# A change to a kernel

A Trainium2 kernel in raw Bass. Each change is traced through the code before it is run; then its result is given, and at the end why.

## The inputs

From the reference program:

~~~python
kernel_name = 'mk_vit_tower_d1_tok_img1024_r4_5d6909'
~~~

The reference program's inputs, by name, type and shape:

~~~text
x: float32 [16, 3, 96, 96]
L0_tok_W: float32 [768, 256]
L0_tok_b: float32 [256]
L0_tok_class_token: float32 [1, 1, 256]
L0_tok_pos_emb: float32 [1, 37, 256]
L0_attn_w_qkv: float32 [256, 768]
L0_attn_w_o: float32 [256, 256]
L0_ffn_w_queries: float32 [256, 256]
L0_ffn_keys: float32 [4, 128, 2, 32]
L0_ffn_down_embed: float32 [4096, 256]
L0_ffn_up_embed: float32 [4096, 256]
L0_ffn_w_gate: float32 [512, 256]
L0_ffn_w_up: float32 [512, 256]
L0_ffn_w_down: float32 [256, 512]
~~~

## The kernel

This version passes the check below. Parts that the changes do not touch are left out, as marked.

~~~python
import concourse.bass as bass
from concourse import mybir
from contextlib import ExitStack
F32 = mybir.dt.float32
F16 = mybir.dt.float16
F32R = mybir.dt.float32r
BF16 = mybir.dt.bfloat16
U32 = mybir.dt.uint32
ALU = mybir.AluOpType
ACT = mybir.ActivationFunctionType
AX = mybir.AxisListType
B, CIN, IMG, PATCH = 16, 3, 96, 16
SIDE = IMG // PATCH
D = 256
S = SIDE * SIDE + 1
T = B * S
KC_TOK = CIN * PATCH * PATCH // 128
DC = D // 128
H, DK = 16, 16
HP = 128 // DK
PER = 111 // S
GROUPS = [(b, min(PER, B - b)) for b in range(0, B, PER)]
ROWS = PER * S
PAIRS = H // 2
FH, NK, FN, TOPK = 4, 128, 32, 8
SLOTS = FH * TOPK
E = 4096
EX = E // NK
INTER = 512
IC = INTER // 128
Q = 4
TQ = T // Q
TQP = 160
TT = 32
TILES = TQP // TT
TP = Q * TQP
BANK = 512
HALF = T // 2
ACT_HEADS = (1, 4, 7)
SEGS = [4, 4, 6, 6, 12]
ROUND = 8
RING = 4
EPS = 1e-5
WSCALE = float(2 ** 14)
NEG = -1e30
C_ID = 0
C_COS = C_ID + 128
C_SIN = C_COS + S
C_CAUSAL = C_SIN + S
C_HEAD = C_CAUSAL + S
C_PAR = C_HEAD + HP
C_IOTA = C_PAR + 2 * DK
C_ALL = C_IOTA + 128
def valid(j):
    return min(TT, TQ - j * TT)
def vit_tower(nc, x, w_tok, b_tok, cls_tok, pos, w_qkv, w_o, w_queries, keys, down_e, up_e,
              w_gate, w_up, w_down, consts, out):
    ctx = ExitStack()
    with ctx:
        def sb(name, shape, dt=F32):
            return ctx.enter_context(nc.sbuf_tensor(name, shape, dt))
        def sem(name):
            return ctx.enter_context(nc.semaphore(name))
        con = sb("con", [128, C_ALL])
        ident = con[:, C_ID:C_ID + 128]
# ... lines 66 to 71 left out
        A = late[:, 0:slot_a_words].bitcast(F16).rearrange("p (i a q x t) -> p i a q x t", i=RING, a=2, q=Q, x=EX)
        w_at = [0]
        def late_part(*dims):
            width = dims[0] * dims[1]
            w_at[0] += width
            return late[:, w_at[0] - width:w_at[0]].rearrange("p (a b) -> p a b", a=dims[0])
# ... lines 78 to 93 left out
        big = sb("big", [128, EX * T])
        sil = big[:, :].rearrange("p (e t) -> p e t", e=EX)
        at = 0
        def part(width):
            nonlocal at
            at += width
            assert at <= EX * T
            return big[:, at - width:at]
# ... lines 102 to 108 left out
        slots = sb("slots", [128, slot_words])
        slots_h = slots[:, :].bitcast(F16)
        R = slots_h[:, 0:RING * ROUND * 128].rearrange("p (i y t) -> p i y t", i=RING, y=128)
        nat = slots[:, 0:14 * D].rearrange("p (a n) -> p a n", n=D)
        wq_nat, gate_nat, up_nat = nat[:, 0:2, :], nat[:, 2:6, :], nat[:, 6:10, :]
        down_nat = slots[:, 10 * D:14 * D].rearrange("p (a n) -> p a n", a=2)
        hn_nat = slots[:, 0:DC * T].rearrange("p (k t) -> p k t", k=DC)
        ue_flat = ue[:, :, :].rearrange("p e n -> p (e n)")
        qpad = ue_flat[:, 0:2 * B * ROWS].rearrange("p (a b r) -> p a b r", a=2, b=B)
        vblk = ue_flat[:, 2 * B * ROWS:2 * B * ROWS + B * D].rearrange("p (b c) -> p b c", b=B)
        x_re = ue_flat[:, 2 * B * ROWS:2 * B * ROWS + CIN * PATCH * IMG].rearrange(
            "p (c w n) -> p c w n", c=CIN, w=SIDE)
        xnT = actT[:, :, :].rearrange("p c t -> p (c t)")[:, 0:DC * T].rearrange("p (k t) -> p k t", k=DC)
        wqkv = part(DC * 3 * D).rearrange("p (k n) -> p k n", k=DC)
        wsw = part(DC * 2 * D).rearrange("p (k n) -> p k n", k=DC)
        wo = part(DC * D).rearrange("p (k n) -> p k n", k=DC)
        posful = part(D)
        addend = part(D)
        h = part(len(GROUPS) * D).rearrange("p (g n) -> p g n", n=D)
        keys_nat = part(FH * 2 * FN).rearrange("p (a h n) -> p a h n", h=FH, a=2)
        pr = part(2 * H * S).rearrange("p (g h s) -> p g h s", g=2, h=H)
        pT = part(2 * PAIRS * ROWS).rearrange("p (g c r) -> p g c r", g=2, c=PAIRS)
        vT = big[:, at - 2 * (H * S + PAIRS * ROWS):at - 2 * (H * S + PAIRS * ROWS) + 2 * DC * T].rearrange(
            "p (k b two s) -> p k b two s", k=DC, b=B, two=2)
        oT = part(2 * 2 * ROWS).rearrange("p (g a r) -> p g a r", g=2, a=2)
        xn = sb("xn", [128, 2, D])
        stats = sb("stats", [128, 6])
        mv = sb("mv", [128, 2])
        rs = sb("rs", [128, 4])
        red = sb("red", [128, 3, H])
# ... lines 139 to 157 left out
        rot = qT[:, :, 0:T]
        kT = sg[:, :]
        ps = ctx.enter_context(nc.psum_tensor("ps", [128, 8, 512], F32))
        def flat(bank, width):
            return ps[:, bank:bank + 2, :].rearrange("p a c -> p (a c)")[:, 0:width]
        h_dram = nc.dram_tensor("h_scratch", (T, D), F32, kind="Internal").ap()
        ld_con, ld_wtok, ld_pos, ld_bias = sem("ld_con"), sem("ld_wtok"), sem("ld_pos"), sem("ld_bias")
        ld_x = [sem(f"ld_x{c}") for c in range(CIN)]
        ld_qkv, ld_wo, ld_nat, ld_ue = sem("ld_qkv"), sem("ld_wo"), sem("ld_nat"), sem("ld_ue")
        ld_de = [sem("ld_de0"), sem("ld_de1")]
        ld_res, st_h = sem("ld_res"), sem("st_h")
        st_out = [sem("st_out0"), sem("st_out1")]
        dve_chain, act_chain, pool_chain = sem("dve_chain"), sem("act_chain"), sem("pool_chain")
        s_const, s_zero = sem("s_const"), sem("s_zero")
        pe_nat, act_nat, re_dve, re_act = sem("pe_nat"), sem("act_nat"), sem("re_dve"), sem("re_act")
        pe_patch, patch_dve, patch_act = sem("pe_patch"), sem("patch_dve"), sem("patch_act")
        pe_emb, xn_ready, pe_xn, xnT_ready = sem("pe_emb"), sem("xn_ready"), sem("pe_xn"), sem("xnT_ready")
        sw_ready, pe_qk, rope_done, kT_ready, kexp_dve, kexp_act = (
            sem("sw_ready"), sem("pe_qk"), sem("rope_done"), sem("kT_ready"), sem("kexp_dve"), sem("kexp_act"))
        pe_vT, vT_ready, pe_v, v_ready = sem("pe_vT"), sem("vT_ready"), sem("pe_v"), sem("v_ready")
        pe_sc, sc_sub, exp_done, prob_ready = sem("pe_sc"), sem("sc_sub"), sem("exp_done"), sem("prob_ready")
        pe_pT, pT_ready, pe_o, oT_ready, pe_wo = (
            sem("pe_pT"), sem("pT_ready"), sem("pe_o"), sem("oT_ready"), sem("pe_wo"))
        hn_ready, pe_hn, hn_nat_ready, hnT_ready, h_ready = (
            sem("hn_ready"), sem("pe_hn"), sem("hn_nat_ready"), sem("hnT_ready"), sem("h_ready"))
# ... lines 183 to 185 left out
        split_ready, hn_hi_ready, hn_lo_ready = sem("split_ready"), sem("hn_hi_ready"), sem("hn_lo_ready")
        pe_deT, deT_ready, pe_s, sil_ready = sem("pe_deT"), sem("deT_ready"), sem("pe_s"), sem("sil_ready")
        lg_ready, lg_exp, slots_ready = sem("lg_ready"), sem("lg_exp"), sem("slots_ready")
        pe_p, g_ready, pe_out, fin_ready = sem("pe_p"), sem("g_ready"), sem("pe_out"), sem("fin_ready")
        NG = len(GROUPS)
        NG_BANKS = 6
        def load_pixels(queue, c):
            queue.dma_start(x_sb[0:SIDE * B, c].rearrange("p a w -> p (a w)"),
                            x[:, c, :, :].rearrange("b (r a) w -> r b (a w)", r=SIDE)).then_inc(ld_x[c], 16)
        block = ctx.enter_context(nc.Block())
        @block.sync
        def _(sp):
            for c in (0, 2):
                load_pixels(sp, c)
            sp.dma_start(posful[0:ROWS, :], pos[0:1, :, :].broadcast_to([PER, S, D])).then_inc(ld_pos, 16)
            sp.dma_start(addend[0:ROWS, :], b_tok.rearrange("(a n) -> a n", a=1).broadcast_to([ROWS, D])
                         ).then_inc(ld_bias, 16)
            sp.wait_ge(ld_bias, 16)
            sp.dma_start(addend[0:ROWS:S, :], cls_tok[0, :, :].broadcast_to([PER, D])).then_inc(ld_pos, 16)
            sp.dma_start(wqkv[:, :, :], w_qkv.rearrange("(k p) n -> p k n", p=128)).then_inc(ld_qkv, 16)
            sp.dma_start(wq_nat, w_queries.rearrange("(a p) n -> p a n", p=128)).then_inc(ld_nat, 16)
            sp.dma_start(gate_nat, w_gate.rearrange("(a p) n -> p a n", p=128)).then_inc(ld_nat, 16)
            sp.dma_start(up_nat, w_up.rearrange("(a p) n -> p a n", p=128)).then_inc(ld_nat, 16)
            sp.dma_start(down_nat, w_down.rearrange("(a p) n -> p a n", p=128)).then_inc(ld_nat, 16)
            for p in range(2):
                sp.dma_start(keys_nat[:, p], keys[:, :, p, :].rearrange("h k n -> k h n")).then_inc(ld_nat, 16)
            sp.dma_start(wo[:, :, :], w_o.rearrange("(k p) n -> p k n", p=128)).then_inc(ld_wo, 16)
            for gi, (b0, n) in enumerate(GROUPS):
                sp.wait_ge(h_ready, gi + 1)
                sp.dma_start(h_dram[b0 * S:(b0 + n) * S, :], h[0:n * S, gi, :]).then_inc(st_h, 16)
            sp.wait_ge(pe_wo, NG)
            up_v = up_e.rearrange("(e p) n -> p e n", p=128)
            for c in range(4):
                w = EX // 4
                sp.dma_start(ue[:, c * w:(c + 1) * w, :], up_v[:, c * w:(c + 1) * w, :]).then_inc(ld_ue, 16)
            sp.wait_ge(st_h, 16 * NG)
            sp.wait_ge(pe_s, EX)
            for j in range(TILES):
                v = valid(j)
                for g in range(Q):
                    t0 = g * TQ + j * TT
                    sp.dma_start(resid[g * v:(g + 1) * v, j, :], h_dram[t0:t0 + v, :]).then_inc(ld_res, 16)
            for j in range(TILES):
                v = valid(j)
                sp.wait_ge(fin_ready, j + 1)
                for g in range(Q):
                    t0 = g * TQ + j * TT
                    sp.dma_start(out[t0:t0 + v, :], fin[g * v:(g + 1) * v, j % 2, :]).then_inc(st_out[j % 2], 16)
            for i in range(2):
                sp.wait_ge(st_out[i], 16 * Q * len(range(i, TILES, 2)))
        @block.gpsimd
        def _(pool):
            nc.gpsimd.memset(patchT.rearrange("p k (b s) -> p k b s", s=S)[:, :, :, 0:1], 0.0).then_inc(s_zero, 1)
            nc.gpsimd.memset(qpad, 0.0).then_inc(s_zero, 1)
            nc.gpsimd.memset(keysBD[:, :, :, :], 0.0).then_inc(s_zero, 1)
            nc.gpsimd.memset(hnT[:, :, 4 * 128:TP], 0.0).then_inc(s_zero, 1)
            pool.wait_ge(ld_qkv, 16)
            for k in range(DC):
                pair = wqkv[:, k, 0:2 * D].rearrange("p (c two) -> p c two", two=2)
                twin = wsw[:, k, :].rearrange("p (c two) -> p c two", two=2)
                nc.gpsimd.tensor_scalar(twin[:, :, 0], pair[:, :, 1], -1.0, None, ALU.mult).then_inc(sw_ready, 1)
                nc.gpsimd.tensor_copy(twin[:, :, 1], pair[:, :, 0]).then_inc(sw_ready, 1)
            for e2 in range(EX // 2 + 1):
                if e2 < EX // 2:
                    if e2 >= 2:
                        pool.wait_ge(split_ready, 2 * (e2 - 1))
                    pool.dma_start(de[:, e2 % 2, :, :],
                                   down_e[e2 * 256:(e2 + 1) * 256, :].rearrange("(a p) n -> p a n", p=128)
                                   ).then_inc(ld_de[e2 % 2], 16)
                if e2 == EX // 2 - 1:
                    pool.wait_ge(pe_sim, 2 * TILES)
                    pool.wait_ge(pe_gu, IC)
                    nc.gpsimd.memset(late[:, 0:slot_a_words], 0.0).then_inc(s_zero, 1)
                if e2 >= 1:
                    i = e2 - 1
                    pool.wait_ge(ld_de[i % 2], 16 * (i // 2 + 1))
                    if i >= 2:
                        pool.wait_ge(pe_deT, 2 * (i - 1))
                    nc.gpsimd.tensor_copy(de_hi[:, i % 2], de[:, i % 2]).then_inc(split_ready, 1)
                    pool.wait_ge(split_ready, 2 * i + 1)
                    nc.gpsimd.tensor_tensor(de_lo[:, i % 2], de[:, i % 2], de_hi[:, i % 2].bitcast(F32),
                                            ALU.subtract).then_inc(split_ready, 1)
        @block.scalar
        def _(act):
            act.dma_start(con[:, :], consts[:, :]).then_inc(ld_con, 16)
            load_pixels(act, 1)
            act.dma_start(wtok[:, :, :], w_tok.rearrange("(k p) n -> p k n", p=128)).then_inc(ld_wtok, 16)
            act.wait_ge(ld_con, 16)
            nc.scalar.copy(ident_h[:, :], ident).then_inc(s_const, 1)
            nc.scalar.copy(ident_r[:, :], ident).then_inc(s_const, 1)
            nc.scalar.copy(causal_h[:, :], con[:, C_CAUSAL:C_CAUSAL + S]).then_inc(s_const, 1)
            act.wait_ge(ld_x[CIN - 1], 16)
            for w in range(SIDE):
                nc.scalar.copy(x_re[0:SIDE * B, CIN - 1, w, :].rearrange("p (r n) -> p r n", r=PATCH),
                               x_sb[0:SIDE * B, CIN - 1, :, w * PATCH:(w + 1) * PATCH]).then_inc(re_act, 1)
            act.wait_ge(s_zero, 1)
            for u in range(1, 2 * KC_TOK, 2):
                act.wait_ge(pe_patch, u + 1)
                kc, half = divmod(u, 2)
                dst = patchT[:, kc, :].rearrange("p (b s) -> p b s", s=S)[:, :, 1:]
                dst = dst.rearrange("p b (r c) -> p c r b", c=SIDE)[:, 3 * half:3 * half + 3]
                nc.scalar.copy(dst, ps[:, u % 4, 0:3 * SIDE * B].rearrange("p (c r b) -> p c r b", c=3, b=B)
                               ).then_inc(patch_act, 1)
            nc.scalar.copy(iota_rep[:, :, :], con[:, C_IOTA:C_IOTA + 128].unsqueeze(2).broadcast_to([128, 128, ROUND])
                           ).then_inc(s_const, 1)
            for gi, (b0, n) in enumerate(GROUPS):
                act.wait_ge(pe_xn, gi + 1)
                r = n * S
                nc.scalar.copy(xnT[:, :, b0 * S:b0 * S + r],
                               ps[:, 6 + gi % 2, 0:2 * r].rearrange("p (k t) -> p k t", k=2)).then_inc(xnT_ready, 1)
            for u in range(8):
                act.wait_ge(pe_nat, u + 1)
                src = ps[:, u % 2, :].rearrange("p (a b) -> p a b", a=4)
                if u == 0:
                    dst = wqT[:, :, :].rearrange("p k (a b) -> p (k a) b", a=2)
                elif u < 3:
                    dst = gateT[:, u - 1, :].rearrange("p (a b) -> p a b", a=4)
                elif u < 5:
# ... lines 304 to 308 left out
                if dst is not None:
                    nc.scalar.copy(dst, src).then_inc(act_nat, 1)
                else:
                    act.wait_ge(s_zero, 3)
                    for hh in range(FH):
                        nc.scalar.copy(keysBD[32 * hh:32 * hh + 32, :, hh, :],
                                       ps[32 * hh:32 * hh + 32, u % 2, 0:256].rearrange("p (a b) -> p a b", a=2)
                                       ).then_inc(act_nat, 1)
            for a in range(2):
                act.wait_ge(kT_ready, a + 1)
                for hh in ACT_HEADS:
                    nc.scalar.mul(kexp[:, a, :, hh, :], kT.rearrange("p (b s) -> p b s", s=S),
                                  con[:, C_HEAD + hh:C_HEAD + hh + 1]).then_inc(kexp_act, 1)
            for c in range(DC):
                act.wait_ge(pe_vT, c + 1)
                src = ps[:, 4 * c:4 * c + 2, 0:HALF].rearrange("p a (b s) -> p a b s", s=S)
                for i in range(2):
                    nc.scalar.copy(vT[:, c, :, i, :].rearrange("p (a b) s -> p a b s", a=2), src
                                   ).then_inc(vT_ready, 1)
            def exponentials(gi):
                r = GROUPS[gi][1] * S
                act.wait_ge(sc_sub, gi + 1)
                nc.scalar.activation(pr[0:r, gi % 2], pr[0:r, gi % 2], ACT.Exp,
                                     scale=DK ** -0.5).then_inc(exp_done, 1)
            def hn_copy(gi):
                b0, n = GROUPS[gi]
                r = n * S
                act.wait_ge(pe_hn, gi + 1)
                nc.scalar.copy(hn_nat[:, :, b0 * S:b0 * S + r],
                               ps[:, 7, 0:2 * r].rearrange("p (k t) -> p k t", k=2)).then_inc(hn_nat_ready, 1)
            exponentials(0)
            exponentials(1)
            for gi, (b0, n) in enumerate(GROUPS):
                r = n * S
                act.wait_ge(pe_pT, gi + 1)
                if gi >= 2:
                    act.wait_ge(pe_o, gi - 1)
                nc.scalar.copy(pT[0:2 * S, gi % 2, :, 0:r].rearrange("p (a c) r -> p a c r", a=2),
                               ps[0:2 * S, 2:4, 0:4 * r].rearrange("p a (c r) -> p a c r", c=4)
                               ).then_inc(pT_ready, 1)
                act.wait_ge(pe_o, gi + 1)
                if gi >= 2:
                    act.wait_ge(pe_wo, gi - 1)
                nc.scalar.copy(oT[:, gi % 2, :, 0:r],
                               ps[:, 4, 0:256].rearrange("p (a r) -> p a r", a=2)[:, :, 0:r]).then_inc(oT_ready, 1)
# ... lines 354 to 357 left out
            hn_copy(NG - 1)
            act.wait_ge(s_zero, 4)
            act.wait_ge(hn_nat_ready, NG)
            for j in range(TILES):
                v = valid(j)
                nc.scalar.copy(hnT[:, :, j * 128:(j + 1) * 128].rearrange("p k (q t) -> p k q t", q=Q)[:, :, :, 0:v],
                               hn_nat.rearrange("p k (q t) -> p k q t", q=Q)[:, :, :, j * TT:j * TT + v]
                               ).then_inc(hnT_ready, 1)
            act.wait_ge(hnT_ready, TILES)
            nc.scalar.copy(hn_hi[:, :, :], hnT[:, :, :]).then_inc(hn_hi_ready, 1)
            for p in range(2):
                act.wait_ge(pe_q, p + 1)
                nc.scalar.copy(qT[:, p, :], flat(2 * p, TP)).then_inc(qT_ready, 1)
            def deT_copy(e):
                act.wait_ge(pe_deT, e + 1)
                if e >= 3:
                    act.wait_ge(pe_s, e - 2)
                nc.scalar.copy(deT[:, e % 3], ps[:, e % 2, :].bitcast(F32R)
                               .rearrange("p (i k y) -> p i k y", i=2, k=DC)).then_inc(deT_ready, 1)
            e = 0
            deT_copy(0)
            deT_copy(1)
            act.wait_ge(st_h, 16 * NG)
            for j, seg in enumerate(SEGS):
                for i in range(seg):
                    if j == TILES - 1 and i == 5:
                        act.wait_ge(lg_ready, TILES)
                        nc.scalar.activation(ex[:, :, :, :], ex[:, :, :, :], ACT.Exp).then_inc(lg_exp, 1)
                    if e + 2 < EX:
                        deT_copy(e + 2)
                    act.wait_ge(pe_s, e + 1)
                    nc.scalar.activation(sil[:, e, :], flat(2 + 2 * (e % 2), T), ACT.Silu).then_inc(sil_ready, 1)
                    e += 1
                if j < IC:
                    act.wait_ge(pe_gate, j + 1)
                    if j >= 1:
                        act.wait_ge(gu_done, j)
                    nc.scalar.activation(sg[:, :], flat(2, T), ACT.Silu).then_inc(gate_act, 1)
        @block.vector
        def _(dve):
            counts, newest = {}, []
            def chain(ins, then=dve_chain):
                counts[then] = counts.get(then, 0) + 1
                ins.then_inc(then, 1)
                newest[:] = [(then, counts[then])]
            def behind():
                dve.wait_ge(*newest[0])
            def norm(rows, src, dst, then):
                behind()
                chain(nc.vector.bn_stats(stats[0:rows, :], src))
                behind()
                chain(nc.vector.bn_aggr(mv[0:rows, :], stats[0:rows, :]))
                behind()
                v, nhalf, y, a = (rs[0:rows, i:i + 1] for i in range(4))
                bits = rs[:, :].bitcast(mybir.dt.int32)
                chain(nc.vector.tensor_scalar(v, mv[0:rows, 1:2], EPS, None, ALU.add))
                behind()
                chain(nc.vector.tensor_scalar(nhalf, v, -0.5, None, ALU.mult))
                chain(nc.vector.tensor_scalar(bits[0:rows, 3:4], bits[0:rows, 0:1], 1, None,
                                              ALU.logical_shift_right))
                behind()
                chain(nc.vector.tensor_scalar(bits[0:rows, 2:3], bits[0:rows, 3:4], -1.0, float(0x5f3759df),
                                              ALU.mult, ALU.add))
                for _ in range(3):
                    behind()
                    chain(nc.vector.scalar_tensor_tensor(a, y, nhalf, y, ALU.mult, ALU.mult))
                    behind()
                    chain(nc.vector.scalar_tensor_tensor(y, a, 1.5, y, ALU.add, ALU.mult))
                behind()
                chain(nc.vector.tensor_scalar(dst, src, mv[0:rows, 0:1], y,
                                              ALU.subtract, ALU.mult), then)
            for c in range(CIN - 1):
                dve.wait_ge(ld_x[c], 16)
                for w in range(SIDE):
                    chain(nc.vector.tensor_copy(x_re[0:SIDE * B, c, w, :].rearrange("p (r n) -> p r n", r=PATCH),
                                                x_sb[0:SIDE * B, c, :, w * PATCH:(w + 1) * PATCH]), re_dve)
            dve.wait_ge(ld_pos, 16 * 2)
            chain(nc.vector.tensor_tensor(posful[0:ROWS, :], posful[0:ROWS, :], addend[0:ROWS, :], ALU.add))
            dve.wait_ge(s_zero, 1)
            for u in range(0, 2 * KC_TOK, 2):
                dve.wait_ge(pe_patch, u + 1)
                kc = u // 2
                dst = patchT[:, kc, :].rearrange("p (b s) -> p b s", s=S)[:, :, 1:]
                dst = dst.rearrange("p b (r c) -> p c r b", c=SIDE)[:, 0:3]
                chain(nc.vector.tensor_copy(dst, ps[:, u % 4, 0:3 * SIDE * B]
                                            .rearrange("p (c r b) -> p c r b", c=3, b=B)), patch_dve)
            for gi, (b0, n) in enumerate(GROUPS):
                r = n * S
                dve.wait_ge(pe_emb, gi + 1)
                behind()
                chain(nc.vector.tensor_tensor(h[0:r, gi, :], ps[0:r, (4 + gi) % NG_BANKS, 0:D], posful[0:r, :], ALU.add))
                if gi >= 2:
                    dve.wait_ge(pe_xn, gi - 1)
                norm(r, h[0:r, gi, :], xn[0:r, gi % 2, :], xn_ready)
            cosb = con[:, C_COS:C_COS + S].unsqueeze(1).unsqueeze(1).broadcast_to([128, 2, B // 2, S])
            sinb = con[:, C_SIN:C_SIN + S].unsqueeze(1).unsqueeze(1).broadcast_to([128, 2, B // 2, S])
            for u in range(4):
                half = u % 2
                dve.wait_ge(pe_qk, u + 1)
                k0 = 4 * (u % 2)
                plain = ps[:, k0:k0 + 2, 0:HALF].rearrange("p a (b s) -> p a b s", s=S)
# ... lines 459 to 465 left out
                if u >= 2:
                    if u == 2:
                        dve.wait_ge(s_zero, 2)
                    nb = B - B % PER
                    v = [rot[:, i, 0:nb * S].rearrange("p (g i s) -> p g i s", i=PER, s=S) for i in (0, 1)]
                    base = qpad[:, half, 0:nb, :].rearrange("p (g i) r -> p g i r", i=PER)
                    for i in range(PER):
                        chain(nc.vector.tensor_tensor(base[:, :, i, i * S:(i + 1) * S], v[0][:, :, i, :],
                                                      v[1][:, :, i, :], ALU.add))
                    chain(nc.vector.tensor_tensor(qpad[:, half, nb:B, 0:S],
                                                  rot[:, 0, nb * S:].rearrange("p (b s) -> p b s", s=S),
                                                  rot[:, 1, nb * S:].rearrange("p (b s) -> p b s", s=S), ALU.add))
                else:
                    if half == 1:
                        dve.wait_ge(kexp_act, len(ACT_HEADS))
                    chain(nc.vector.tensor_tensor(kT, rot[:, 0, :], rot[:, 1, :], ALU.add), kT_ready)
                    behind()
                    for hh in range(HP):
                        if hh in ACT_HEADS:
                            continue
                        chain(nc.vector.tensor_scalar(kexp[:, half, :, hh, :], kT.rearrange("p (b s) -> p b s", s=S),
                                                      con[:, C_HEAD + hh:C_HEAD + hh + 1], None, ALU.mult), kexp_dve)
            par = con[0:2 * S, C_PAR:C_PAR + 2 * DK].unsqueeze(1).broadcast_to([2 * S, 2 * PAIRS, 2 * DK])
            for u in range(B // 2):
                dve.wait_ge(pe_v, u + 1)
                chain(nc.vector.tensor_tensor(
                    vblk[0:2 * S, 2 * u:2 * u + 2, :].rearrange("p b (c d) -> p (b c) d", d=2 * DK),
                    ps[0:2 * S, u % 4, :].rearrange("p (c d) -> p c d", d=2 * DK), par, ALU.mult), v_ready)
            def softmax_front(gi):
                r = GROUPS[gi][1] * S
                dve.wait_ge(pe_sc, gi + 1)
                if gi >= 2:
                    dve.wait_ge(pe_pT, gi - 1)
                sc = ps[0:r, 0:2, 0:HALF].rearrange("p a (h s) -> p a h s", s=S)
                behind()
                chain(nc.vector.tensor_reduce(red[0:r, 0, :].rearrange("p (a h) -> p a h", a=2), sc, AX.X, ALU.max))
                behind()
                chain(nc.vector.tensor_tensor(pr[0:r, gi % 2].rearrange("p (a h) s -> p a h s", a=2), sc,
                                              red[0:r, 0, :].rearrange("p (a h) -> p a h", a=2).unsqueeze(3)
                                              .broadcast_to([r, 2, HP, S]), ALU.subtract), sc_sub)
            def softmax_back(gi):
                r = GROUPS[gi][1] * S
                dve.wait_ge(exp_done, gi + 1)
                behind()
                chain(nc.vector.tensor_reduce(red[0:r, 1, :], pr[0:r, gi % 2], AX.X, ALU.add))
                behind()
                chain(nc.vector.reciprocal(red[0:r, 2, :], red[0:r, 1, :]))
                behind()
                chain(nc.vector.tensor_tensor(pr[0:r, gi % 2], pr[0:r, gi % 2],
                                              red[0:r, 2, :].unsqueeze(2).broadcast_to([r, H, S]), ALU.mult),
                      prob_ready)
            def hidden(gi):
                r = GROUPS[gi][1] * S
                dve.wait_ge(pe_wo, gi + 1)
                behind()
                chain(nc.vector.tensor_tensor(h[0:r, gi, :], ps[0:r, 5 + gi % 2, 0:D], h[0:r, gi, :], ALU.add), h_ready)
                if gi >= 2:
                    dve.wait_ge(pe_hn, gi - 1)
                norm(r, h[0:r, gi, :], xn[0:r, gi % 2, :], hn_ready)
            softmax_front(0)
            softmax_front(1)
            softmax_back(0)
            for gi in range(1, NG):
                softmax_back(gi)
                if gi + 1 < NG:
                    softmax_front(gi + 1)
                hidden(gi - 1)
            hidden(NG - 1)
            dve.wait_ge(hn_hi_ready, 1)
            chain(nc.vector.tensor_tensor(hn_lo[:, :, :], hnT[:, :, :], hn_hi[:, :, :].bitcast(F32), ALU.subtract),
                  hn_lo_ready)
            iota8 = con[:, C_IOTA:C_IOTA + TOPK]
            rounds = [(j, t0, min(ROUND, valid(j) - t0)) for j in range(TILES) for t0 in range(0, valid(j), ROUND)]
            def build_slots(i):
                j, t0, w = rounds[i]
                if i == 0:
                    dve.wait_ge(s_zero, 5)
                if i >= RING:
                    dve.wait_ge(pe_p, i - RING + 1)
                s_i = i % RING
                behind()
# ... lines 547 to 559 left out
            for j in range(TILES):
                for p in range(2):
                    dve.wait_ge(pe_sim, 2 * j + p + 1)
                    simv = ps[:, 6 + p, :].rearrange("p (h k) -> p h k", h=FH)
                    behind()
# ... lines 565 to 608 left out
                if j < IC:
                    dve.wait_ge(gate_act, j + 1)
                    dve.wait_ge(pe_gu, j + 1)
                    chain(nc.vector.scalar_tensor_tensor(actT[:, j, :], sg[:, :], WSCALE, flat(4, T), ALU.mult,
                                                         ALU.mult), gu_done)
            dve.wait_ge(lg_exp, 1)
            exf = ex[:, :, :, :].rearrange("p j h k -> p (j h) k")
            denf = den[:, :, :].rearrange("p j h -> p (j h)")
# ... lines 617 to 631 left out
            for i in range(RING):
                build_slots(i)
            dve.wait_ge(sil_ready, EX)
            n_p = 0
            def finish(j):
                v = valid(j)
                dve.wait_ge(pe_out, j + 1)
                if j == 0:
                    dve.wait_ge(ld_res, 16 * Q * TILES)
                if j >= 2:
                    dve.wait_ge(st_out[j % 2], 16 * Q * (j // 2))
                chain(nc.vector.scalar_tensor_tensor(fin[0:Q * v, j % 2, :], ps[0:Q * v, 4 + j % 2, 0:D],
                                                     1.0 / WSCALE, resid[0:Q * v, j, :], ALU.mult, ALU.add),
                      fin_ready)
            for i, (j, t0, w) in enumerate(rounds):
                dve.wait_ge(pe_p, i + 1)
                pv = flat(2 * (i % 2), Q * EX * w).rearrange("p (t q e) -> p q e t", e=EX, q=Q)
                dst = sil[:, :, j * 128:j * 128 + Q * valid(j)].rearrange("p e (q t) -> p q e t", q=Q)
# ... lines 650 to 661 left out
        def _(pe):
# ... lines 663 to 680 left out
            pe.wait_ge(ld_wtok, 16)
            def rows_T(gi, ready, bank, done):
                r = GROUPS[gi][1] * S
                pe.wait_ge(ready, gi + 1)
                for k in range(DC):
                    last = tr(ps[:, bank, k * r:(k + 1) * r], xn[0:r, gi % 2, k * 128:(k + 1) * 128],
                              ident[0:r, 0:r])
                last.then_inc(done, 1)
            for gi, (b0, n) in enumerate(GROUPS):
                r = n * S
                for k in range(KC_TOK):
                    last = mm(ps[0:r, (4 + gi) % NG_BANKS, 0:D], patchT[:, k, b0 * S:b0 * S + r], wtok[:, k, :],
                              start=(k == 0), stop=(k == KC_TOK - 1))
                last.then_inc(pe_emb, 1)
                if gi >= 1:
                    if gi >= 3:
                        pe.wait_ge(xnT_ready, gi - 2)
                    rows_T(gi - 1, xn_ready, 6 + (gi - 1) % 2, pe_xn)
            pe.wait_ge(xnT_ready, NG - 2)
            rows_T(NG - 1, xn_ready, 6 + (NG - 1) % 2, pe_xn)
            pe.wait_ge(ld_nat, 16 * 6)
            blocks = []
            blocks.append([wq_nat[:, a, k * 128:(k + 1) * 128] for k in range(2) for a in range(2)])
            for src in (gate_nat, up_nat):
                for k in range(2):
                    blocks.append([src[:, a, k * 128:(k + 1) * 128] for a in range(4)])
            for k2 in range(2):
                blocks.append([down_nat[:, a, k * 128:(k + 1) * 128] for k in (2 * k2, 2 * k2 + 1) for a in range(2)])
            blocks.append([keys_nat[:, p].rearrange("p h n -> p (h n)") for p in range(2)])
            for u, bl in enumerate(blocks):
                if u >= 2:
                    pe.wait_ge(act_nat, u - 1)
                for i, src in enumerate(bl):
                    last = tr(ps[:, u % 2, i * 128:(i + 1) * 128], src, ident)
                last.then_inc(pe_nat, 3 if u == len(blocks) - 1 else 1)
            pe.wait_ge(xnT_ready, NG)
            pe.wait_ge(sw_ready, 2 * DC)
            pe.wait_ge(act_nat, 7 + FH)
            for u in range(4):
                if u >= 2:
                    pe.wait_ge(rope_done, u - 1)
                for i, w in enumerate((wqkv, wsw)):
                    for a in range(2):
                        for k in range(DC):
                            c = (u + 2) % 4
                            last = mm(ps[:, 4 * (u % 2) + 2 * i + a, 0:HALF], w[:, k, c * 128:(c + 1) * 128],
                                      xnT[:, k, a * HALF:(a + 1) * HALF], start=(k == 0), stop=(k == DC - 1))
                last.then_inc(pe_qk, 1)
            for c in range(DC):
                pe.wait_ge(rope_done, 3 + c)
                for a in range(2):
                    for k in range(DC):
                        last = mm(ps[:, 4 * c + a, 0:HALF], wqkv[:, k, 2 * D + c * 128:2 * D + (c + 1) * 128],
                                  xnT[:, k, a * HALF:(a + 1) * HALF], start=(k == 0), stop=(k == DC - 1))
                last.then_inc(pe_vT, 1)
            pe.wait_ge(vT_ready, 4)
            for u in range(B // 2):
                if u >= 4:
                    pe.wait_ge(v_ready, u - 3)
                for i in range(2):
                    b = 2 * u + i
                    for c in range(DC):
                        last = tr(ps[0:2 * S, u % 4, i * D + c * 128:i * D + (c + 1) * 128],
                                  vT[:, c, b, :, :].rearrange("p two s -> p (two s)"), ident)
                last.then_inc(pe_v, 1)
            pe.wait_ge(v_ready, B // 2)
            pe.wait_ge(kexp_dve, 2 * (HP - len(ACT_HEADS)))
            pe.wait_ge(kexp_act, 2 * len(ACT_HEADS))
            pe.wait_ge(s_const, 4)
            pe.wait_ge(ld_wo, 16)
            def scores(gi, a):
                b0, n = GROUPS[gi]
                r = n * S
                if gi >= 1 and a == 0:
                    pe.wait_ge(sc_sub, gi)
                bank = a
                mm(ps[0:r, bank, 0:HALF], ident_h[0:r, 0:r],
                   causal_h[0:r, :].unsqueeze(1).broadcast_to([r, HP, S]), start=True, stop=False)
                for i in range(n):
                    last = mm(ps[0:r, bank, 0:HALF], qpad[:, a, b0 + i, 0:r],
                              kexp[:, a, b0 + i].rearrange("p h s -> p (h s)"), start=False, stop=(i == n - 1))
                if a == 1:
                    last.then_inc(pe_sc, 1)
            def probs_T(gi):
                r = GROUPS[gi][1] * S
                pe.wait_ge(prob_ready, gi + 1)
                if gi >= 1:
                    pe.wait_ge(pT_ready, gi)
                for c in range(PAIRS):
                    last = tr(ps[0:2 * S, 2 + c // 4, (c % 4) * r:(c % 4 + 1) * r],
                              pr[0:r, gi % 2, 2 * c:2 * c + 2, :].rearrange("p h s -> p (h s)"), ident[0:r, 0:r])
                last.then_inc(pe_pT, 1)
# ... lines 773 to 786 left out
            def project(gi):
                r = GROUPS[gi][1] * S
                pe.wait_ge(oT_ready, gi + 1)
                if gi >= 2:
                    pe.wait_ge(h_ready, gi - 1)
                for k in range(DC):
                    last = mm(ps[0:r, 5 + gi % 2, 0:D], oT[:, gi % 2, k, 0:r], wo[:, k, :], start=(k == 0),
                              stop=(k == DC - 1))
                last.then_inc(pe_wo, 1)
            for gi in range(2):
                for a in range(2):
                    scores(gi, a)
            for gi in range(NG):
                probs_T(gi)
                if gi + 2 < NG:
                    scores(gi + 2, 0)
                attend(gi)
                if gi + 2 < NG:
                    scores(gi + 2, 1)
                project(gi)
                if gi >= 1:
                    if gi >= 2:
                        pe.wait_ge(hn_nat_ready, gi - 1)
                    rows_T(gi - 1, hn_ready, 7, pe_hn)
            pe.wait_ge(hn_nat_ready, NG - 1)
            rows_T(NG - 1, hn_ready, 7, pe_hn)
            pe.wait_ge(hnT_ready, TILES)
# ... lines 814 to 821 left out
            def sims(j, p):
                if j >= 1:
                    pe.wait_ge(sim_read, 2 * (j - 1) + p + 1)
                mm(ps[:, 6 + p, :], qT[:, p, j * 128:(j + 1) * 128],
                   keysBD[:, p, :, :].rearrange("p h k -> p (h k)"), start=True, stop=True).then_inc(pe_sim, 1)
            pe.wait_ge(qT_ready, 2)
            sims(0, 0)
            sims(0, 1)
            def tokens(src, k, a):
                if a == 0:
                    return src[:, k, 0:BANK]
                return src[:, k, BANK:TP].rearrange("p (q t) -> p q t", q=Q)[:, :, 0:valid(TILES - 1)]
            width = (BANK, T - BANK)
            def gated(bank, w, c, done):
                for a in range(2):
                    for k in range(DC):
                        last = mm(ps[:, bank + a, 0:width[a]], w[:, k, c * 128:(c + 1) * 128], tokens(hnT, k, a),
                                  start=(k == 0), stop=(k == DC - 1))
                last.then_inc(done, 1)
            def de_T(e):
                i = (e // 2) % 2
                if e % 2 == 0:
                    pe.wait_ge(split_ready, 2 * (e // 2 + 1))
                if e >= 2:
                    pe.wait_ge(deT_ready, e - 1)
                for n, src in enumerate((de_hi, de_lo)):
                    for k in range(DC):
                        last = tr(ps[:, e % 2, (2 * n + k) * 128:(2 * n + k + 1) * 128].bitcast(F32R),
                                  src[:, i, e % 2, k * 128:(k + 1) * 128], ident_r[:, :])
                last.then_inc(pe_deT, 1)
# ... lines 852 to 856 left out
            for j, seg in enumerate(SEGS):
                for _ in range(seg):
# ... lines 859 to 863 left out
                    for a in range(2):
                        parts = [(i, src, k) for k in range(DC) for i, src in ((0, hn_hi), (0, hn_lo), (1, hn_hi))]
                        for n, (i, src, k) in enumerate(parts):
                            last = mm(ps[:, 2 + 2 * (e % 2) + a, 0:width[a]], deT[:, e % 3, i, k, :],
                                      tokens(src, k, a), start=(n == 0), stop=(n == len(parts) - 1))
                    last.then_inc(pe_s, 1)
                    e += 1
                if j < IC:
# ... lines 872 to 937 left out
_INS = ["x", "L0_tok_W", "L0_tok_b", "L0_tok_class_token", "L0_tok_pos_emb", "L0_attn_w_qkv", "L0_attn_w_o",
        "L0_ffn_w_queries", "L0_ffn_keys", "L0_ffn_down_embed", "L0_ffn_up_embed", "L0_ffn_w_gate",
        "L0_ffn_w_up", "L0_ffn_w_down"]
def kernel(**inputs):
# ... lines 942 to 946 left out
    for name in _INS:
        a = _np.ascontiguousarray(inputs[name])
        arrays[f"in_{name}"] = a
        args.append(nc.dram_tensor(f"in_{name}", a.shape, mybir.dt.from_np(a.dtype), kind="ExternalInput").ap())
    c = constants()
    arrays["in_consts"] = c
    args.append(nc.dram_tensor("in_consts", c.shape, F32, kind="ExternalInput").ap())
    out = nc.dram_tensor("out_0", (T, D), F32, kind="ExternalOutput").ap()
# ... lines 955 to 958 left out
~~~

## The check

Each version is built for the chip and then run in the instruction-level simulator with its race detector on. The run must end, and the outputs must be finite and agree with the reference within bounds. A version can fail by a data race, a semaphore race, a deadlock, NaN or inf, wrong values, a read of memory that it has not written, or a refusal by the build. The simulator fills memory that was never written with NaN and refuses most reads of bytes that still belong to an earlier tile. The race detector takes semaphore waits and drains, with what follows from them, as order. Queue order serves between TensorE's matmuls and transposes, except in the row-tile case below; on another engine it does not order a compute instruction's write after an earlier compute instruction's read, whatever the distance. It also counts as data races, when nothing orders them, two engines on one PSUM bank and 32-partition quadrant, reads included; two matmuls from different row tiles of one tiling mode into one bank and quadrant; and two Pool instructions in which different Q7 cores both read or both write the same 16 partitions, the cores being counted from each operand's start partition. A wait on an engine's compute instruction covers its earlier compute instructions. Most reads of SBUF or PSUM bytes last written under another tensor's name are refused, padding included.

## Change 1, to the kernel above

~~~diff
--- before.py
+++ after.py
@@ -172,8 +172,8 @@
         pe_nat, act_nat, re_dve, re_act = sem("pe_nat"), sem("act_nat"), sem("re_dve"), sem("re_act")
         pe_patch, patch_dve, patch_act = sem("pe_patch"), sem("patch_dve"), sem("patch_act")
         pe_emb, xn_ready, pe_xn, xnT_ready = sem("pe_emb"), sem("xn_ready"), sem("pe_xn"), sem("xnT_ready")
-        sw_ready, pe_qk, rope_done, kT_ready, kexp_dve, kexp_act = (
-            sem("sw_ready"), sem("pe_qk"), sem("rope_done"), sem("kT_ready"), sem("kexp_dve"), sem("kexp_act"))
+        sw_ready, q_ready, pe_qk, rope_done, kT_ready, kexp_dve, kexp_act = (
+            sem("sw_ready"), sem("q_ready"), sem("pe_qk"), sem("rope_done"), sem("kT_ready"), sem("kexp_dve"), sem("kexp_act"))
         pe_vT, vT_ready, pe_v, v_ready = sem("pe_vT"), sem("vT_ready"), sem("pe_v"), sem("v_ready")
         pe_sc, sc_sub, exp_done, prob_ready = sem("pe_sc"), sem("sc_sub"), sem("exp_done"), sem("prob_ready")
         pe_pT, pT_ready, pe_o, oT_ready, pe_wo = (
@@ -189,13 +189,14 @@
         pe_p, g_ready, pe_out, fin_ready = sem("pe_p"), sem("g_ready"), sem("pe_out"), sem("fin_ready")
         NG = len(GROUPS)
         NG_BANKS = 6
+        NORMED_AT = {2: NG - 2, 6: NG - 1}
         def load_pixels(queue, c):
             queue.dma_start(x_sb[0:SIDE * B, c].rearrange("p a w -> p (a w)"),
                             x[:, c, :, :].rearrange("b (r a) w -> r b (a w)", r=SIDE)).then_inc(ld_x[c], 16)
         block = ctx.enter_context(nc.Block())
         @block.sync
         def _(sp):
-            for c in (0, 2):
+            for c in range(CIN - 1):
                 load_pixels(sp, c)
             sp.dma_start(posful[0:ROWS, :], pos[0:1, :, :].broadcast_to([PER, S, D])).then_inc(ld_pos, 16)
             sp.dma_start(addend[0:ROWS, :], b_tok.rearrange("(a n) -> a n", a=1).broadcast_to([ROWS, D])
@@ -217,6 +218,7 @@
             up_v = up_e.rearrange("(e p) n -> p e n", p=128)
             for c in range(4):
                 w = EX // 4
+                sp.wait_ge(pe_s, 4 * (c + 1))
                 sp.dma_start(ue[:, c * w:(c + 1) * w, :], up_v[:, c * w:(c + 1) * w, :]).then_inc(ld_ue, 16)
             sp.wait_ge(st_h, 16 * NG)
             sp.wait_ge(pe_s, EX)
@@ -268,7 +270,7 @@
         @block.scalar
         def _(act):
             act.dma_start(con[:, :], consts[:, :]).then_inc(ld_con, 16)
-            load_pixels(act, 1)
+            load_pixels(act, CIN - 1)
             act.dma_start(wtok[:, :, :], w_tok.rearrange("(k p) n -> p k n", p=128)).then_inc(ld_wtok, 16)
             act.wait_ge(ld_con, 16)
             nc.scalar.copy(ident_h[:, :], ident).then_inc(s_const, 1)
@@ -288,12 +290,17 @@
                                ).then_inc(patch_act, 1)
             nc.scalar.copy(iota_rep[:, :, :], con[:, C_IOTA:C_IOTA + 128].unsqueeze(2).broadcast_to([128, 128, ROUND])
                            ).then_inc(s_const, 1)
-            for gi, (b0, n) in enumerate(GROUPS):
+            def xn_copy(gi):
+                b0, n = GROUPS[gi]
                 act.wait_ge(pe_xn, gi + 1)
                 r = n * S
                 nc.scalar.copy(xnT[:, :, b0 * S:b0 * S + r],
                                ps[:, 6 + gi % 2, 0:2 * r].rearrange("p (k t) -> p k t", k=2)).then_inc(xnT_ready, 1)
+            for gi in range(NG - 2):
+                xn_copy(gi)
             for u in range(8):
+                if u in NORMED_AT:
+                    xn_copy(NORMED_AT[u])
                 act.wait_ge(pe_nat, u + 1)
                 src = ps[:, u % 2, :].rearrange("p (a b) -> p a b", a=4)
                 if u == 0:
@@ -321,7 +328,7 @@
                                   con[:, C_HEAD + hh:C_HEAD + hh + 1]).then_inc(kexp_act, 1)
             for c in range(DC):
                 act.wait_ge(pe_vT, c + 1)
-                src = ps[:, 4 * c:4 * c + 2, 0:HALF].rearrange("p a (b s) -> p a b s", s=S)
+                src = ps[:, 2 + 2 * c:4 + 2 * c, 0:HALF].rearrange("p a (b s) -> p a b s", s=S)
                 for i in range(2):
                     nc.scalar.copy(vT[:, c, :, i, :].rearrange("p (a b) s -> p a b s", a=2), src
                                    ).then_inc(vT_ready, 1)
@@ -431,8 +438,6 @@
                 for w in range(SIDE):
                     chain(nc.vector.tensor_copy(x_re[0:SIDE * B, c, w, :].rearrange("p (r n) -> p r n", r=PATCH),
                                                 x_sb[0:SIDE * B, c, :, w * PATCH:(w + 1) * PATCH]), re_dve)
-            dve.wait_ge(ld_pos, 16 * 2)
-            chain(nc.vector.tensor_tensor(posful[0:ROWS, :], posful[0:ROWS, :], addend[0:ROWS, :], ALU.add))
             dve.wait_ge(s_zero, 1)
             for u in range(0, 2 * KC_TOK, 2):
                 dve.wait_ge(pe_patch, u + 1)
@@ -441,6 +446,8 @@
                 dst = dst.rearrange("p b (r c) -> p c r b", c=SIDE)[:, 0:3]
                 chain(nc.vector.tensor_copy(dst, ps[:, u % 4, 0:3 * SIDE * B]
                                             .rearrange("p (c r b) -> p c r b", c=3, b=B)), patch_dve)
+            dve.wait_ge(ld_pos, 16 * 2)
+            chain(nc.vector.tensor_tensor(posful[0:ROWS, :], posful[0:ROWS, :], addend[0:ROWS, :], ALU.add))
             for gi, (b0, n) in enumerate(GROUPS):
                 r = n * S
                 dve.wait_ge(pe_emb, gi + 1)
@@ -471,10 +478,11 @@
                     base = qpad[:, half, 0:nb, :].rearrange("p (g i) r -> p g i r", i=PER)
                     for i in range(PER):
                         chain(nc.vector.tensor_tensor(base[:, :, i, i * S:(i + 1) * S], v[0][:, :, i, :],
-                                                      v[1][:, :, i, :], ALU.add))
+                                                      v[1][:, :, i, :], ALU.add), q_ready)
                     chain(nc.vector.tensor_tensor(qpad[:, half, nb:B, 0:S],
                                                   rot[:, 0, nb * S:].rearrange("p (b s) -> p b s", s=S),
-                                                  rot[:, 1, nb * S:].rearrange("p (b s) -> p b s", s=S), ALU.add))
+                                                  rot[:, 1, nb * S:].rearrange("p (b s) -> p b s", s=S), ALU.add),
+                          q_ready)
                 else:
                     if half == 1:
                         dve.wait_ge(kexp_act, len(ACT_HEADS))
@@ -486,11 +494,12 @@
                         chain(nc.vector.tensor_scalar(kexp[:, half, :, hh, :], kT.rearrange("p (b s) -> p b s", s=S),
                                                       con[:, C_HEAD + hh:C_HEAD + hh + 1], None, ALU.mult), kexp_dve)
             par = con[0:2 * S, C_PAR:C_PAR + 2 * DK].unsqueeze(1).broadcast_to([2 * S, 2 * PAIRS, 2 * DK])
-            for u in range(B // 2):
-                dve.wait_ge(pe_v, u + 1)
-                chain(nc.vector.tensor_tensor(
-                    vblk[0:2 * S, 2 * u:2 * u + 2, :].rearrange("p b (c d) -> p (b c) d", d=2 * DK),
-                    ps[0:2 * S, u % 4, :].rearrange("p (c d) -> p c d", d=2 * DK), par, ALU.mult), v_ready)
+            def values(pairs):
+                for u in pairs:
+                    dve.wait_ge(pe_v, u + 1)
+                    chain(nc.vector.tensor_tensor(
+                        vblk[0:2 * S, 2 * u:2 * u + 2, :].rearrange("p b (c d) -> p (b c) d", d=2 * DK),
+                        ps[0:2 * S, 2 + u % 4, :].rearrange("p (c d) -> p c d", d=2 * DK), par, ALU.mult), v_ready)
             def softmax_front(gi):
                 r = GROUPS[gi][1] * S
                 dve.wait_ge(pe_sc, gi + 1)
@@ -523,8 +532,10 @@
                     dve.wait_ge(pe_hn, gi - 1)
                 norm(r, h[0:r, gi, :], xn[0:r, gi % 2, :], hn_ready)
             softmax_front(0)
+            values(range(0, B // 4))
+            softmax_back(0)
+            values(range(B // 4, B // 2))
             softmax_front(1)
-            softmax_back(0)
             for gi in range(1, NG):
                 softmax_back(gi)
                 if gi + 1 < NG:
@@ -692,12 +703,10 @@
                     last = mm(ps[0:r, (4 + gi) % NG_BANKS, 0:D], patchT[:, k, b0 * S:b0 * S + r], wtok[:, k, :],
                               start=(k == 0), stop=(k == KC_TOK - 1))
                 last.then_inc(pe_emb, 1)
-                if gi >= 1:
+                if 1 <= gi < NG - 1:
                     if gi >= 3:
                         pe.wait_ge(xnT_ready, gi - 2)
                     rows_T(gi - 1, xn_ready, 6 + (gi - 1) % 2, pe_xn)
-            pe.wait_ge(xnT_ready, NG - 2)
-            rows_T(NG - 1, xn_ready, 6 + (NG - 1) % 2, pe_xn)
             pe.wait_ge(ld_nat, 16 * 6)
             blocks = []
             blocks.append([wq_nat[:, a, k * 128:(k + 1) * 128] for k in range(2) for a in range(2)])
@@ -708,6 +717,10 @@
                 blocks.append([down_nat[:, a, k * 128:(k + 1) * 128] for k in (2 * k2, 2 * k2 + 1) for a in range(2)])
             blocks.append([keys_nat[:, p].rearrange("p h n -> p (h n)") for p in range(2)])
             for u, bl in enumerate(blocks):
+                if u in NORMED_AT:
+                    gi = NORMED_AT[u]
+                    pe.wait_ge(xnT_ready, gi - 1)
+                    rows_T(gi, xn_ready, 6 + gi % 2, pe_xn)
                 if u >= 2:
                     pe.wait_ge(act_nat, u - 1)
                 for i, src in enumerate(bl):
@@ -730,24 +743,9 @@
                 pe.wait_ge(rope_done, 3 + c)
                 for a in range(2):
                     for k in range(DC):
-                        last = mm(ps[:, 4 * c + a, 0:HALF], wqkv[:, k, 2 * D + c * 128:2 * D + (c + 1) * 128],
+                        last = mm(ps[:, 2 + 2 * c + a, 0:HALF], wqkv[:, k, 2 * D + c * 128:2 * D + (c + 1) * 128],
                                   xnT[:, k, a * HALF:(a + 1) * HALF], start=(k == 0), stop=(k == DC - 1))
                 last.then_inc(pe_vT, 1)
-            pe.wait_ge(vT_ready, 4)
-            for u in range(B // 2):
-                if u >= 4:
-                    pe.wait_ge(v_ready, u - 3)
-                for i in range(2):
-                    b = 2 * u + i
-                    for c in range(DC):
-                        last = tr(ps[0:2 * S, u % 4, i * D + c * 128:i * D + (c + 1) * 128],
-                                  vT[:, c, b, :, :].rearrange("p two s -> p (two s)"), ident)
-                last.then_inc(pe_v, 1)
-            pe.wait_ge(v_ready, B // 2)
-            pe.wait_ge(kexp_dve, 2 * (HP - len(ACT_HEADS)))
-            pe.wait_ge(kexp_act, 2 * len(ACT_HEADS))
-            pe.wait_ge(s_const, 4)
-            pe.wait_ge(ld_wo, 16)
             def scores(gi, a):
                 b0, n = GROUPS[gi]
                 r = n * S
@@ -793,9 +791,26 @@
                     last = mm(ps[0:r, 5 + gi % 2, 0:D], oT[:, gi % 2, k, 0:r], wo[:, k, :], start=(k == 0),
                               stop=(k == DC - 1))
                 last.then_inc(pe_wo, 1)
-            for gi in range(2):
-                for a in range(2):
-                    scores(gi, a)
+            pe.wait_ge(q_ready, 2 * (PER + 1))
+            pe.wait_ge(kexp_dve, 2 * (HP - len(ACT_HEADS)))
+            pe.wait_ge(kexp_act, 2 * len(ACT_HEADS))
+            pe.wait_ge(s_const, 4)
+            scores(0, 0)
+            scores(0, 1)
+            pe.wait_ge(vT_ready, 4)
+            for u in range(B // 2):
+                if u >= 4:
+                    pe.wait_ge(v_ready, u - 3)
+                for i in range(2):
+                    b = 2 * u + i
+                    for c in range(DC):
+                        last = tr(ps[0:2 * S, 2 + u % 4, i * D + c * 128:i * D + (c + 1) * 128],
+                                  vT[:, c, b, :, :].rearrange("p two s -> p (two s)"), ident)
+                last.then_inc(pe_v, 1)
+            scores(1, 0)
+            scores(1, 1)
+            pe.wait_ge(v_ready, B // 2)
+            pe.wait_ge(ld_wo, 16)
             for gi in range(NG):
                 probs_T(gi)
                 if gi + 2 < NG:
~~~

### Trace

1. The hunks, in diff order.
 - New semaphore `q_ready`.
 - `NORMED_AT = {2: NG-2, 6: NG-1}`; sync now loads pixel channels 0 and 1, the scalar queue channel 2.
 - A `pe_s` wait before each `ue` DMA.
 - ACT: xnT copies 4 and 5 move into the `u` loop of weight copies; vT sources become banks 2-3 and 4-5.
 - DVE: the `posful` add moves behind the patch copies; the `qpad` adds increment `q_ready`; `values` reads banks 2..5 and is split around softmax group 0.
 - PE: `rows_T` 4 and 5 move into the block loop; vT matmuls use banks 2+2c; the V transposes move behind `scores(0, *)`, and `scores(1, *)` follows them.

2. Constants. S = 37, T = 592, PER = 3, and GROUPS starts at 0, 3, 6, 9, 12, 15, so NG = 6 and the last group has n = 1. ROWS = 111, HALF = 296, EX = 32. `NORMED_AT` is {2: 4, 6: 5}.

3. Pixels. `ld_x[2]` is awaited by ACT and is now issued by ACT; `ld_x[0]` and `ld_x[1]` are awaited by DVE. Each channel is still loaded exactly once on its own semaphore. Closed.

4. Does `sp.wait_ge(pe_s, 4 * (c + 1))` stall? The thresholds are 4, 8, 12, 16, and `pe_s` ends at 32. The `h_dram` stores that ACT awaits through `st_h` are issued earlier on sync, so they are not behind it. Where the experts code awaits `ld_ue` is left out; nothing printed contradicts the thresholds.

5. The moved `posful` add. The first h add calls `behind()`, whose newest entry is now the `posful` add on `dve_chain`, so its result is complete before it is read. `ld_pos` at 32 still precedes it.

6. xnT. The embedding loop now transposes groups 0..3 (trips gi = 1..4), in banks 6, 7, 6, 7; at gi = 3 it awaits `xnT_ready` 1, at gi = 4 it awaits 2.
 - Block u = 2 awaits 3 before group 4 refills bank 6, last read by copy 2. Block u = 6 awaits 4 before group 5 refills bank 7, last read by copy 3.
 - Block 0 and block 1 write banks 0 and 1, which held embedding groups 2 and 3. `rows_T(3)` awaited `xn_ready` 4, and the wait covers DVE's earlier h adds for those groups.
 - Embedding groups 4 and 5 sit in banks 2 and 3, and are covered by `xn_ready` 5 and 6 before the QK matmuls.
 - ACT runs u = 0, 1, then `xn_copy(4)`, which awaits `pe_xn` 5; PE issues that transpose ahead of its `act_nat` wait at u = 2. The u = 6 case has the same shape. DVE at gi = 5 awaits `pe_xn` 4, supplied inside the embedding loop. No cycle.

7. vT banks. c = 0 writes banks 2 and 3 after `rope_done` 3; c = 1 writes 4 and 5 after 4. The rope lines are partly left out, but QK at u = 2 already rewrites banks 0..3 after `rope_done` 1, so one count is meant to cover all four banks. ACT reads `2 + 2 * c:4 + 2 * c`, the same banks.

8. `q_ready`. For u = 2 and u = 3 there are PER + 1 = 4 increments each, 8 in all, and PE awaits `2 * (PER + 1)` = 8. This replaces the cover the old `v_ready` wait gave `qpad`. `kexp_dve`, `kexp_act` and `s_const` waits still precede the scores. The removed `v_ready` and `ld_wo` waits reappear before the group loop.

9. PSUM in the new attention opening. `scores(0)` uses banks 0 and 1; QK data there was read before `rope_done` 3. The V transposes use banks 2 + u % 4 = 2..5, after `vT_ready` 4, so ACT's reads of 2..5 are finished. u = 4 awaits `v_ready` 1 before refilling bank 2. `scores(1)` awaits `sc_sub` 1, after DVE read banks 0 and 1. No bank conflict shows here.

10. Progress. DVE: front(0), values 0..3, back(0), values 4..7, front(1). PE at u = 7 needs `v_ready` 4, available before back(0). back(0) needs `exp_done` 1, which ACT gives after its vT copies and `sc_sub` 1. `scores(1)` needs only `sc_sub` 1. ACT then awaits `sc_sub` 2, which front(1) provides. No deadlock.

11. Softmax now runs earlier: which bytes does it write, and are they still in use? `pr = part(2 * H * S)` is 1184 words and `pT = part(2 * PAIRS * ROWS)` is 1776 words. `vT` starts at `at - 2 * (H * S + PAIRS * ROWS)`, which is at - 2 × (592 + 888) = at - 2960, evaluated right after `pT`. That is exactly the first word of `pr`. `vT` is 2 × 2 × 592 = 2368 words long, so it covers all of `pr` and part of `pT`. The definition is unchanged by the diff.
 - `pr[0:111, 0]` is words 0..591. In `vT`, order (k b two s), one b takes 74 words, so these words are `vT[:, 0, 0..7]`.

12. Does any wait separate them? front(0) writes `pr[0:r, gi % 2]` after `dve.wait_ge(pe_sc, 1)` and DVE's own chain. PE increments `pe_sc` at the end of `scores(0, 1)`, and only after that executes `pe.wait_ge(vT_ready, 4)` and the transposes reading `vT[:, c, b, :, :]`.
 - Before the change, the transposes and `v_ready` 8 preceded every score, so `pr` was written only when `vT` was dead. Those waits have moved behind `scores(0)`.
 - DVE awaits neither `vT_ready` nor `pe_v` before front(0). Earlier DVE waits such as `kexp_act` 3 precede the vT copies on ACT.
 - Hence front(0)'s write is unordered with ACT's copies into `vT[:, 0]` and with PE's reads for u = 0..3 (b = 0..7).

13. The later accesses. back(0) follows `pe_v` 4, which covers b = 0..7 of both channels, and front(1), words 592..1183, follows `pe_v` 8. Those are ordered; front(0) alone is not. ACT's exponentials for group 0 share the same words after `sc_sub` and would rewrite live vT data as well: they are also unordered with PE's reads.

14. Forecast. The banks, counts and progress hold on the printed lines. The overlap of `pr` slot 0 with `vT` channel 0 has no ordering on any schedule, so the race detector is expected to stop on it. Corrupted V values would be the consequence but come later than the reported race.

Verdict before the run: it fails with a data race (chance of passing: 3 in 100).

### Result

The version failed with a data race.

~~~text
RaceCondition: Single-core race (core 0)
WRITE(big) without proper synchronization with prior op READ(big) which is PE instruction #163, but this WRITE is only synchronized with PE instructions through #162.
Prior Instruction I-1849 :  PE Matmult wait:S[vT_ready]>=4 out=[dt.float32@ps_set+1024:[[4096, 74], [1, 128]]] in=[dt.float32@con_set:[[407, 128], [1, 128]], dt.float32@big_set+15072:[[18944, 128], [1, 74]]] start_tensor_calc=True stop_tensor_calc=True is_transpose=True tile_size=(128, 128) tile_position=(0, 0) 
Current Instruction I-825 : DVE TensorTensor wait:S[dve_chain]>=84 out=[dt.float32@big_set+15072:[[18944, 111], [1, 592]]] in=[dt.float32@ps_set:[[4096, 111], [512, 2], [1, 296]], dt.float32@red_set:[[48, 111], [1, 16], [0, 37]]] op=AluOpType.subtract  update:S[sc_sub]++1
  F
~~~

## Trying a fix

Steps 11 and 12 found it: I-825 is front(0)'s `sc_sub` write of 592 words at `big_set+15072`; PE I-1849 reads 74 there after `vT_ready` 4. Ending `vT` where `pT` ends frees `pr` slot 0 and keeps the early scores.

~~~diff
--- before.py
+++ after.py
@@ -129,5 +129,5 @@
         pr = part(2 * H * S).rearrange("p (g h s) -> p g h s", g=2, h=H)
         pT = part(2 * PAIRS * ROWS).rearrange("p (g c r) -> p g c r", g=2, c=PAIRS)
-        vT = big[:, at - 2 * (H * S + PAIRS * ROWS):at - 2 * (H * S + PAIRS * ROWS) + 2 * DC * T].rearrange(
+        vT = big[:, at - 2 * DC * T:at].rearrange(
             "p (k b two s) -> p k b two s", k=DC, b=B, two=2)
         oT = part(2 * 2 * ROWS).rearrange("p (g a r) -> p g a r", g=2, a=2)
~~~

`vT` now covers words 592 to 2959 of the 2960 that `pr` and `pT` hold, so front(0), the first exponential and back(0) touch only free words. `pr` slot 1 is written after `pe_v` 8, and `pT` after `pe_pT` 1, both behind every V transpose. The total of `big` is unchanged. The risk is a left-out alias of the last 592 words, or a fault of the other hunks that the first race hid; neither shows on the printed lines. Chance of passing: 90 in 100.

The patched version passed the check.

The run confirms that ending `vT` at the end of `pT` cures the fault, with no order added and no part of the change given up; the patched version was not run on a chip. `vT` still shares `pr` slot 1, whose first softmax write follows `pe_sc` 2 and `pe_v` 8, both behind the V transposes. The other hunks passed together, none alone. By the printed lines, a DVE wait for `pe_v` 4 ahead of front(0)'s subtract would also serve (not run), but would give up its overlap with the V transposes of u = 0..3.

## Why change 1 failed

The deciding rule comes from the check: a write must be ordered, by waits or drains and what follows from them, after an earlier read of the same bytes on another engine. Formerly the V transposes and `pe.wait_ge(v_ready, B // 2)` came before every score, so `pe_sc` covered them too. The Trainium skill's page "Trainium Architecture — The Big Picture" says engines run in parallel and unsynced access to the same memory is a real hazard, so a chip could transpose softmax values as V (not run).

The trace in hindsight. The forecast was right. Steps 11 and 12 decided it, and both hold. Step 12's unordered ACT copies into `vT[:, 0]` and step 13's ACT exponentials on the same words are named by no message; the patched version removes those overlaps along with the reported one. It keeps `vT` over `pr` slot 1 and all of `pT`, where step 13's `pe_v` 8 gives the order for front(1), and the copies into `pT` follow `pe_pT` 1. It keeps the moved banks, counts and waits of steps 3 to 10, and the simulator raised nothing against them. Step 4 noted the left-out `ld_ue` waits, and step 7 took the meaning of `rope_done` partly from left-out lines.

To carry over. When work on one engine is moved ahead of the last reads of a buffer, list every buffer laid over the same words and check that each write to those words which the moved work lets start is still ordered after those reads. Here an overlay of `vT` on `pr` was safe through the old order of scores after transposes.
